# A change to a kernel

A Trainium2 kernel in Tile. Each change is traced through the code before it is run; then its result is given, and at the end why.

## The inputs

From the reference program:

~~~python
kernel_name = 'mk_adj_resnorm_d2_adj_512_050c91'
_drawn_inputs = setup_inputs
def setup_inputs(seed: int = 0):
    np.random.seed(seed)
    _w = jnp.asarray
    def _rec_inputs():
        import jax
        import jax.numpy as jnp
        _gk = jax.random.key(seed)
        x = -0.0002928 + 1 * jax.random.normal(jax.random.fold_in(_gk, 1), (3327, 512), jnp.float32)
        _a = jax.random.bernoulli(jax.random.fold_in(_gk, 2), 0.00961827, (3327, 3327))
        _af = _a.astype(jnp.float32)
        adj = _af
        return x, adj
    x, adj = _rec_inputs()
    def _L0_gnn_setup():
        import jax, jax.numpy as jnp
        import numpy as np
        N = 8192
        D = 512
        L = 2
        NEG_SLOPE = 0.01
        def _gat_layer(x, W, adj):
            proj = x @ W
            Wh, Ws = jnp.split(proj, 2, axis=-1)
            scores = Wh @ Ws.T
            a = jax.nn.softmax(scores, axis=-1) * adj
            out = a @ Wh
            out = out + x
            return jax.nn.leaky_relu(out, NEG_SLOPE)
        key = jax.random.key(seed)
        k1, k2, k3 = jax.random.split(key, 3)
        inputs = jax.random.normal(k1, (N, D), dtype=jnp.float32)
        adj = jax.random.randint(k2, (N, N), 0, 2).astype(jnp.float32)
        W_stack = jax.random.normal(k3, (L, D, 2 * D), dtype=jnp.float32) * (1.0 / np.sqrt(D))
        return {'inputs': inputs, 'adj': adj, 'W_stack': W_stack}
    _L0_gnn_all = _L0_gnn_setup()
    _L0_gnn_in = {k: v for k, v in _L0_gnn_all.items() if k in ('W_stack', )}
    del _L0_gnn_all
    def _L1_gnn_setup():
        import jax, jax.numpy as jnp
        import numpy as np
        def _bin_sign(v):
            return jnp.sign(v)
        def _bin_sign_z(v):
            return jnp.maximum(jnp.sign(v), 0.0)
        key = jax.random.key(seed)
        k1, k2, k3 = jax.random.split(key, 3)
        N, D_IN, D_OUT = (8192, 512, 512)
        x = jax.random.normal(k1, (N, D_IN), dtype=jnp.float32)
        support = jax.random.uniform(k2, (N, N), dtype=jnp.float32)
        weight = jax.random.normal(k3, (D_OUT, D_IN), dtype=jnp.float32)
        return {'x': x, 'support': support, 'weight': weight}
    _L1_gnn_all = _L1_gnn_setup()
    _L1_gnn_in = {k: v for k, v in _L1_gnn_all.items() if k in ('weight', )}
    del _L1_gnn_all
    return {
        "x": x,
        "adj": adj,
        "L0_gnn_W_stack": _L0_gnn_in["W_stack"],
        "L1_gnn_weight": _L1_gnn_in["weight"],
    }
def setup_inputs(seed=0):
    import zlib
    import numpy as np
    out = dict(_drawn_inputs(seed))
    spreads = {}
    factors = {}
    for name, (base, spread) in spreads.items():
        noise = np.random.default_rng([zlib.crc32(name.encode()), seed]).standard_normal(out[name].shape)
        drawn = base * np.exp(spread * noise) if base else spread * noise
        out[name] = jnp.asarray(drawn.astype(out[name].dtype))
    for name, factor in factors.items():
        out[name] = (out[name] * factor).astype(out[name].dtype)
    return out
~~~

## The kernel

This version passes the check below. Parts that the changes do not touch are left out, as marked.

~~~python
from contextlib import ExitStack
import concourse.bass as bass
import concourse.tile as tile
from concourse import mybir
from concourse.bass import ts
from concourse.masks import make_identity
from concourse._compat import with_exitstack
F32 = mybir.dt.float32
F16 = mybir.dt.float16
F8 = mybir.dt.float8e4
BF16 = mybir.dt.bfloat16
I32 = mybir.dt.int32
AF = mybir.ActivationFunctionType
ALU = mybir.AluOpType
AX = mybir.AxisListType
PSUM = bass.MemoryType.PSUM
P = 128
CT = 4
CW = CT * P
B = 32
HW = CW // 2
NEG_SLOPE = 0.01
EPS = 1e-5
FAR = -1e30
# ... lines 25 to 33 left out
):
    nc = tc.nc
    N, D = x.shape
    L = w_stack.shape[0]
    KD = D // P
    HD = D // 2
    NT = -(-N // P)
    NC = -(-NT // CT)
    NQ = NT // 2
    assert NT % 2 == 0 and D == 4 * P
    def rows(t):
        return min(P, N - t * P)
    def tiles_of(c):
        return range(c * CT, min(NT, (c + 1) * CT))
    def halves_of(c):
        return [g for g in (2 * c, 2 * c + 1) if g < NQ]
    def half_tiles(g):
        return (2 * g, 2 * g + 1)
    def half_cols(g):
        return g * HW, min(HW, N - g * HW)
    keep = ctx.enter_context(tc.tile_pool(name="keep", bufs=1))
    ring = ctx.enter_context(tc.tile_pool(name="ring", bufs=2))
    ops = ctx.enter_context(tc.tile_pool(name="ops", bufs=2))
    small = ctx.enter_context(tc.tile_pool(name="small", bufs=4))
    ps_ch = ctx.enter_context(tc.tile_pool(name="ps_ch", bufs=3, space=PSUM))
    ps_acc = ctx.enter_context(tc.tile_pool(name="ps_acc", bufs=4, space=PSUM))
    ps_tr = ctx.enter_context(tc.tile_pool(name="ps_tr", bufs=1, space=PSUM))
    LOOK = 2 * NQ + 4
    SBUFS = LOOK + 3
    def slot(shape, dtype, name):
        return ring.tile(shape, dtype, tag="s", bufs=SBUFS, name=name)
    ident = keep.tile([P, P], F32, name="ident")
    make_identity(nc, ident)
    ident_h = keep.tile([P, P], BF16, name="ident_h")
    nc.vector.tensor_copy(ident_h, ident)
    eps = keep.tile([P, 1], F32, name="eps")
    nc.vector.memset(eps, EPS)
    mv = keep.tile([P, NT, 2], F32, name="mv")
    nc.vector.memset(mv, 1.0)
    rstd = keep.tile([P, NT], F32, name="rstd")
    cnt = keep.tile([P, NQ * NQ], F16, name="cnt")
    nc.vector.memset(cnt, 0.0)
    pad = P - rows(NT - 1)
    there = keep.tile([P, 2], F32, name="there")
    nc.vector.reduce_sum(there[:, 0:1], ident[:, : P - pad], axis=AX.X)
    nc.vector.tensor_scalar(there[:, 1:2], there[:, 0:1], -1.0, -FAR, ALU.add, ALU.mult)
    wh = [keep.tile([P, 3, HD], F32, name=f"wh{q}") for q in range(NQ)]
# ... lines 81 to 89 left out
    def load_rows(eng, dst, src, r):
        cut = r - r % 16
        engines = eng if isinstance(eng, tuple) else (eng,)
        if cut:
            engines[0].dma_start(out=dst[:cut], in_=src[:cut])
        if cut < r:
            engines[-1].dma_start(out=dst[cut:r], in_=src[cut:r])
    def load_laid(eng, dst, src, n):
        full = n // B
        cut = (n - full * B) // 16 * 16
        for a in range(P // B):
            if full:
                eng.dma_start(
                    out=dst[ts(a, B), :full],
                    in_=src[: full * B, ts(a, P)].rearrange("(r v) f -> v r f", v=B),
                )
            for lo, hi in ((0, cut), (cut, n - full * B)):
                if lo < hi:
                    eng.dma_start(
                        out=dst[a * B + lo : a * B + hi, full],
                        in_=src[full * B + lo : full * B + hi, ts(a, P)],
                    )
    def w_rows_of(l, h, k):
        return w_stack[l, :, ts(h, D)].rearrange("(p k) n -> k p n", k=KD)[k]
    def copy_out(n, dst, src):
        if n % 2:
            nc.scalar.copy(dst, src)
        else:
            nc.vector.tensor_copy(dst, src)
    S1, S2, A11, A12, A21, A22, S3, S4 = range(8)
    B11, B21, B22, T4, T1, T2, T3 = range(7)
    def seven(lane, name, multiply, c11, c12, c21, c22, w=HW):
        pool, tag = lane
        bank, held = {}, {}
        def product(i, b, start):
            if start:
                bank[b] = pool.tile([P, HW], F32, tag=tag, name=f"p{b}_{name}")[:, :w]
            multiply(i, bank[b], start)
        def copied(i, b):
            if not held:
                two = slot([P, 2, HW], F32, f"h0_{name}"), slot([P, 2, HW], F32, f"h1_{name}")
                held.update(zip(("p1", "p5", "u2", "u3"), (t[:, e] for t in two for e in (0, 1))))
                held.update({n: t[:, :w] for n, t in held.items()})
            nc.scalar.copy(held[i], bank[b])
        def add(to, a, b):
            nc.vector.tensor_tensor(to, a, b, ALU.add)
        return [
            lambda: (product(1, "Z", True), copied("p1", "Z")),
            lambda: (product(2, "X", True), add(c11, bank["X"], held["p1"])),
            lambda: (product(6, "Z", False), copied("u2", "Z")),
            lambda: (product(5, "Y", True), copied("p5", "Y")),
            lambda: (product(7, "Z", False), copied("u3", "Z"),
                     add(c22, held["p5"], held["u3"])),
            lambda: (product(3, "Y", False), add(c12, bank["Y"], held["u2"])),
            lambda: (product(4, "Z", False), nc.scalar.copy(c21, bank["Z"])),
        ]
    LEFT = dict(zip(range(1, 8), (A11, A12, S4, A22, S1, S2, S3)))
    RIGHT = dict(zip(range(1, 8), (B11, B21, B22, T4, T1, T2, T3)))
    def sums_of(op, *four, eng=nc.vector):
        return [lambda e=e, kind=kind: eng.tensor_tensor(*e, kind) for e, kind in zip(four, op)]
    def left_sums(a11, a12, a21, a22, s1, s2, s3, s4):
        return sums_of(
            (ALU.add, ALU.subtract, ALU.subtract, ALU.subtract),
            (s1, a21, a22), (s2, s1, a11), (s3, a11, a21), (s4, a12, s2),
        )
    def right_sums(b11, b12, b21, b22, t1, t2, t3, t4):
        return sums_of(
            (ALU.subtract,) * 4, (t1, b12, b11), (t2, b22, t1), (t3, b22, b12), (t4, b21, t2)
        )
    def weave(*lists):
        at = [
            ((i + 0.5) / len(part), n, do)
            for n, part in enumerate(lists) for i, do in enumerate(part)
        ]
        for _, _, do in sorted(at, key=lambda e: e[:2]):
            do()
# ... lines 166 to 169 left out
    ROWS = NC - 2
    def turn_x(xT, a, xt):
        nc.vector.transpose(
            xT[:, :, ts(a, P)].rearrange("p k (r v) -> p r k v", v=B),
            xt.rearrange("p r (u k) -> p r k u", u=B),
        )
    def load_w(l, h, tiles=range(KD)):
        for k in tiles:
            w_rows[l, h, k] = slot([P, D], F32, f"w{h}_{l}_{k}")
            nc.sync.dma_start(out=w_rows[l, h, k], in_=w_rows_of(l, h, k))
    def part_w(l, h, k, to):
        nc.scalar.copy(
            to.rearrange("p (e c) -> p e c", c=P),
            w_rows.pop((l, h, k)).rearrange("p (c e) -> p e c", e=KD),
        )
    def left(lo, hi, sums):
        of = {A11: lo[:, :, :HD], A12: hi[:, :, :HD], A21: lo[:, :, HD:], A22: hi[:, :, HD:]}
        of.update({i: sums[:, e] for e, i in enumerate((S1, S2, S3, S4))})
        return of
    def left_w(of):
        return left_sums(*(of[i] for i in (A11, A12, A21, A22, S1, S2, S3, S4)))
    def width(c):
        return HW if len(halves_of(c)) == 2 else P
    def right_x(c, xT, t):
        w = width(c)
        lo, hi = xT[:, 0:2], xT[:, 2:4]
        of = {B11: lo[:, :, :w], B21: hi[:, :, :w], B22: hi[:, :, w : 2 * w]}
        of.update({i: e[:, :, :w] for i, e in zip((T1, T2, T3, T4), t)})
        return of, right_sums(
            of[B11], lo[:, :, w : 2 * w], *(of[i] for i in (B21, B22, T1, T2, T3, T4))
        )
    def load_xs(l, c, q):
        if len(halves_of(c)) == 2:
            groups = (S1, 4), (A22, 3)
        else:
            groups = (A11, 4),
        for i, (a, n) in enumerate(groups):
            t = ops.tile([P, 4 - i, 2, P], F32, tag=f"xs{i}", name=f"xs{i}_{l}_{c}_{q}")
            nc.sync.dma_start(out=t[:, :n], in_=xs_d[l][q][:, a : a + n])
            for e in range(n):
                xs[l, c, q, a + e] = t[:, e]
    def load_values(l, q, b12):
        nc.sync.dma_start(out=wh[q][:, 0], in_=wh_d[l][2 * q][:, :HD])
        nc.sync.dma_start(
            out=wh[q][:, 1:3], in_=wh_d[l][2 * q + 1].rearrange("p (a n) -> p a n", a=2)
        )
        nc.sync.dma_start(out=b12, in_=wh_d[l][2 * q][:, HD:])
    def project(l, pre):
        src = x if l == 0 else x1_d
        xTs, rows_of, of_x = {}, {}, {}
        def load_x(c):
            if c >= NC:
                return
            for t in tiles_of(c):
                some = src[t * P : t * P + rows(t), :]
                if c == 0:
                    xt = slot([P, D], F32, f"xr_{l}_{t}")
                    load_rows(nc.sync, xt, some, rows(t))
                else:
                    xt = slot([P, P // B, P], F32, f"xr_{l}_{t}")
                    if rows(t) < P:
                        nc.gpsimd.memset(xt[:, rows(t) // B :], 0.0)
                    load_laid(nc.sync, xt, some, rows(t))
                rows_of.setdefault(c, []).append(xt)
        def transpose_first(lane):
            pool, tag = lane
            xTs[0] = pre.tile([P, KD, CW], F32, tag="xT", bufs=2, name=f"xT_{l}_0")
            pts = [pool.tile([P, CW], F32, tag=tag, name=f"pxt_{l}_{k}") for k in range(KD)]
            xts = [t.rearrange("r (p k) -> r k p", k=KD) for t in rows_of[0]]
            for a in range(CT):
                for k in range(KD):
                    nc.tensor.transpose(pts[k][:, ts(a, P)], xts[a][:, k], ident)
            for k in range(KD):
                copy_out(k, xTs[0][:, k], pts[k])
                part_w(l, 1, k, m[:, k])
        def transpose_x(c, a):
            if a == 0:
                xTs[c] = pre.tile([P, KD, CW], F32, tag="xT", bufs=2, name=f"xT_{l}_{c}")
            turn_x(xTs[c], a, rows_of[c][a])
        def sums_x(c):
            if c < 2 or c == NC - 1:
                t = [slot([P, 2, HW], F32, f"xt_{l}_{c}_{i}") for i in range(4)]
            else:
                if "one" not in spare:
                    spare["one"] = ops.tile([P, 2, HW], F32, tag="xs1", name=f"xt_{l}")
                units = [spare_of[l][:, 2 * i : 2 * i + 2] for i in range(7)] + [spare["one"]]
                t = units[:4] if c % 2 == 0 else units[4:]
            of_x[c], do = right_x(c, xTs[c], t)
            return do
        spare = {}
        wa = pre.tile([P, KD, D], F32, tag="wa", bufs=1, name=f"wa_{l}")
        m = pre.tile([P, KD, D], F32, tag="m", bufs=1, name=f"wb_{l}")
        asum = pre.tile([P, 4, 2, HD], F32, tag="msum", bufs=1, name=f"wasum_{l}")
        if l == 0:
# ... lines 264 to 266 left out
            spare_of[l] = ops.tile([P, 14, HW], F32, tag="gs", name=f"spare_{l}")
            wsum_of[l] = ops.tile([P, 4, 2, HD], F32, tag="gs", name=f"wbsum_{l}")
            wb_of[l] = m[:, 0:2], m[:, 2:4]
        else:
            xTs[0] = x_first[l]
            of_x[0] = sums_first[l]
# ... lines 273 to 276 left out
        def products(c, name, of_w):
            w = width(c)
            n = len(halves_of(c))
            made = [slot([P, 2, HW], F32, f"{name}_{l}_{c}_{i}") for i in range(2 * n)]
            blocks = made if n == 2 else [
                t[:, :, i * P : (i + 1) * P] for t in made for i in range(2)
            ]
            of = of_x[c]
            def multiply(et):
                def go(i, bank, start):
                    for k in range(2):
                        nc.tensor.matmul(
                            bank, of_w[LEFT[i]][:, k, ts(et, P)], of[RIGHT[i]][:, k],
                            start=(start and k == 0), stop=(k == 1), skip_group_check=True,
                        )
                return go
# ... lines 293 to 297 left out
        def keys(q, lo, hi):
            s12 = slot([P, 2, 2, P], F32, f"s12_{l}_{q}")
            s34 = slot([P, 2, 2, P], F32, f"s34_{l}_{q}")
            raw = [b[:, :, ts(i, P)] for i in range(2) for b in (lo, hi)]
            a11, a12, a21, a22 = raw
            to = xs_d[l][q]
            def out(i, n, t):
                nc.gpsimd.dma_start(out=to[:, i : i + n] if n > 1 else to[:, i], in_=t)
            one, two, three, four = left_sums(
                a11, a12, a21, a22, s12[:, 0], s12[:, 1], s34[:, 0], s34[:, 1]
# ... lines 308 to 312 left out
        def queries(c, made):
            def out(i, t):
                nc.gpsimd.dma_start(out=gs_d[l][c][:, i], in_=t)
            if len(made) == 1:
                return [lambda: [out(i, t) for i, t in zip((B11, B21), made[0])]]
            (b11, b21), (b12, b22) = made
# ... lines 319 to 325 left out
        def turn_rows(t, lo, hi):
            wr = pre.tile([P, P // B, P], F32, tag="wr", bufs=3, name=f"wr_{l}_{t}")
            to = wr.rearrange("p r (u k) -> p r k u", u=B)
            for side, half in enumerate((lo, hi)):
                nc.vector.transpose(
                    to[:, :, 2 * side : 2 * side + 2],
                    half[:, :, ts(t % 2, P)].rearrange("p k (r v) -> p r k v", v=B),
                )
            def store(eng):
                for a in range(P // B):
                    eng.dma_start(
                        out=wh_d[l][t][:, ts(a, P)].rearrange("(r v) f -> v r f", v=B),
                        in_=wr[ts(a, B)],
                    )
            turned.append(store)
        def store_rows(eng=nc.sync):
            while turned:
                turned.pop(0)(eng)
        def begin_values(q):
            rows34[q] = slot([P, 2, HD], F32, f"t34_{l}_{q}")
            load_values(l, q, rows34[q][:, 0])
        def sum_values(q):
            t12, t34 = slot([P, 2, HD], F32, f"t12_{l}_{q}"), rows34.pop(q)
            for do in right_sums(
                wh[q][:, 0], t34[:, 0], wh[q][:, 1], wh[q][:, 2],
                t12[:, 0], t12[:, 1], t34[:, 0], t34[:, 1],
            ):
                do()
            nc.gpsimd.dma_start(out=ws_d[l][q][:, 0:2], in_=t12)
            nc.gpsimd.dma_start(out=ws_d[l][q][:, 2:4], in_=t34)
        rows34, turned = {}, []
        weights = [lambda k=k: part_w(l, 0, k, wa[:, k]) for k in range(KD)] + left_w(of_a)
        if l == 0:
# ... lines 359 to 362 left out
            weights = [b[2], t[2], b[3], t[3]] + weights
        else:
            weights += [
                lambda e=e: nc.scalar.copy(m[:, 2 * e : 2 * e + 2], wb_of[l][e]) for e in range(2)
            ]
        rest = []
        for c in range(NC):
            new = range(len(tiles_of(c + 1))) if c + 1 < NC else ()
            chains, made = products(c, "wsT", of_b if c or l == 0 else first_b)
            turns = [lambda a=a: transpose_x(c + 1, a) for a in new[:2]]
            if c == 0:
# ... lines 374 to 392 left out
            if c == NC - 2:
                gs_of[l] = ops.tile([P, 7, 2, HW], F32, tag="gs", name=f"gs_{l}_0")
# ... lines 395 to 398 left out
        for do in rest:
            do() if do is not store_rows else do(nc.gpsimd)
    bw = []
    def binary_weight(k, wt):
        neg = ring.tile([P, D], BF16, tag="xr", name=f"neg_w_{k}")
        nc.vector.tensor_scalar(neg, wt, 0.0, None, ALU.is_lt)
        sg = keep.tile([P, D], BF16, name=f"bw_{k}")
        nc.vector.scalar_tensor_tensor(sg, wt, 0.0, neg, ALU.is_gt, ALU.subtract)
        bw.append(sg)
    def attention(l, att):
# ... lines 409 to 414 left out
        WS = 3
        def load_gs(c, i):
            if i == 0:
                gs[c] = ops.tile([P, 7, 2, HW], F32, tag="gs", bufs=2, name=f"gs_{l}_{c}")
            if i <= (T3 if len(halves_of(c)) == 2 else B21):
                nc.sync.dma_start(out=gs[c][:, i], in_=gs_d[l][c][:, i])
        def product(c, q, bank, a, b, start):
            if start:
                ch[bank] = ps_ch.tile([P, HW], F32, tag="ch", name=f"p{bank}_{l}_{c}_{q}")
            for k in range(2):
                nc.tensor.matmul(
                    ch[bank], xs[l, c, q, a][:, k], gs[c][:, b, k],
                    start=(start and k == 0), stop=(k == 1), skip_group_check=True,
                )
        def scores(c, q, s):
# ... lines 430 to 435 left out
            def copied(name, bank):
                ch[name] = att.tile([P, HW], F32, tag=name, bufs=1, name=f"{name}_{l}_{c}_{q}")
                nc.scalar.copy(ch[name], ch[bank])
            def z1():
                product(c, q, "Z", A11, B11, True)
                copied("p1", "Z")
            def x2():
                product(c, q, "X", A12, B21, True)
            def add11():
                nc.vector.tensor_tensor(c11, ch["X"], ch["p1"], ALU.add)
            def z6():
                product(c, q, "Z", S2, T2, False)
                copied("u2", "Z")
            def y5():
                product(c, q, "Y", S1, T1, True)
                copied("p5", "Y")
            def z7():
                product(c, q, "Z", S3, T3, False)
                copied("u3", "Z")
            def add22():
                nc.vector.tensor_tensor(c22, ch["p5"], ch["u3"], ALU.add)
            def y3():
                product(c, q, "Y", S4, B22, False)
            def add12():
                nc.vector.tensor_tensor(c12, ch["Y"], ch["u2"], ALU.add)
            def z4():
                product(c, q, "Z", A22, T4, False)
                nc.scalar.copy(c21, ch["Z"])
            def direct(a, k):
                product(c, q, "D", (A11, A12, A21, A22)[2 * a + k], (B11, B21)[k], k == 0)
                if k:
                    nc.scalar.copy(lo[:, a], ch["D"])
            def maximum(i):
                t = sc[i, q]
                if q == NQ - 1 and pad:
                    nc.vector.tensor_scalar(
                        t[:, 1], t[:, 1], there[:, 0:1], there[:, 1:2], ALU.mult, ALU.add
                    )
                if q == 1:
                    top[i] = att.tile([P, 2, HW], F32, tag=f"top{i % 2}", bufs=1,
                                      name=f"top_{l}_{i}")
                    nc.vector.tensor_tensor(top[i], sc[i, 0], t, ALU.max)
                elif q > 1:
                    nc.vector.tensor_tensor(top[i], top[i], t, ALU.max)
            if s == 1:
                after.append((-0.05, lambda: maximum(mine[0])))
                if q == NQ - 1:
                    after.extend(column_max(mine[0]))
                    for i in mine[1:]:
                        for n, (_, do) in zip((2, 2, 3, 4), column_max(i)):
                            early.setdefault(v + n, []).append((0.68, do))
            if len(mine) == 1:
                return [(0.2, lambda: direct(s, 0)), (0.6, lambda: direct(s, 1))]
            if s == 0:
                return [(0.06, z1), (0.31, x2), (0.45, add11), (0.56, z6), (0.81, y5)]
            return [
                (0.02, z7), (0.2, add22), (0.35, y3), (0.5, add12), (0.68, z4),
                (0.62, lambda: maximum(mine[-1])),
            ]
        def column_max(g):
            w = HW // B
            part = small.tile([P, w], F32, tag="mxq", bufs=1, name=f"mxq_{l}_{g}")
            quad = small.tile([P, P // B, w], F32, tag="mx4", bufs=1, name=f"mx4_{l}_{g}")
            whole = small.tile([P, w], F32, tag="mx", bufs=1, name=f"mx_{l}_{g}")
            t = top[g]
            def fold():
                nc.vector.tensor_tensor(t[:, 0], t[:, 0], t[:, 1], ALU.max)
            def turn():
                nc.vector.transpose(t[:, 1], t[:, 0])
                nc.vector.reduce_max(
                    part, t[:, 1].rearrange("p (r u) -> p r u", u=B), axis=AX.X
                )
            def across():
                for a in range(P // B):
                    nc.vector.tensor_copy(quad[:B, a], part[ts(a, B)])
                nc.vector.reduce_max(
                    whole[:B], quad[:B].rearrange("p a r -> p r a"), axis=AX.X
                )
                for a in range(1, P // B):
                    nc.vector.tensor_copy(whole[ts(a, B)], whole[:B])
            def back():
                off[g] = att.tile([P, 1, HW], F32, tag=f"off{g % 2}", bufs=1,
                                  name=f"off_{l}_{g}")
                nc.vector.transpose(
                    off[g][:, 0].rearrange("p (r u) -> p r u", u=B),
                    whole.unsqueeze(2).to_broadcast([P, w, B]),
                )
                if half_cols(g)[1] < HW:
                    nc.vector.memset(off[g][:, 0, half_cols(g)[1] :], -FAR)
            return [(-0.04, fold), (0.2, turn), (0.5, across), (0.7, back)]
        def load_adj(g, q):
            i0, n = half_cols(g)
            at = att.tile([P, 2, HW], F32, tag="adj", bufs=4, name=f"adj_{l}_{g}_{q}")
            adj[g, q] = at
            def some(j, m, w=HW):
                k = j * N + i0
                if k + m * N <= N * N:
                    return adjT.rearrange("j i -> (j i)")[k : k + m * N].rearrange(
                        "(j i) -> j i", i=N
                    )[:, :w]
                return adjT[j : j + m, i0 : i0 + w]
# ... lines 537 to 551 left out
        def shift(g, q):
            s = sc[g, q]
            nc.vector.tensor_tensor(s, s, off[g].to_broadcast([P, 2, HW]), ALU.subtract)
        def exponential(g, q):
            if q == 0:
                total[g] = att.tile([P, 2, HW], F32, tag="total", name=f"total_{l}_{g}")
                nc.scalar.activation(total[g], sc[g, q], AF.Exp)
            nc.scalar.activation(sc[g, q], sc[g, q], AF.Exp)
        def running(g, q):
            if q > 0:
                nc.vector.tensor_tensor(total[g], total[g], sc[g, q], ALU.add)
        def masked(g, q):
            s = sc[g, q]
            nc.vector.tensor_tensor(s, s, adj[g, q], ALU.mult)
            sums(g, q, s)
        def halved(g, q):
            at, t = adj[g, q], adj[g, q, "b"]
            nc.scalar.copy(t[:, 0:2], at[:, :, :P], saturate=False)
            nc.scalar.copy(t[:, 2], at[:, 1, P:], saturate=False)
        def halved_sums(g, q):
            at = adj[g, q]
            t = adj[g, q, "b"] = att.tile(
                [P, 7, P], F8, tag="adj_b", bufs=3, name=f"ab_{l}_{g}_{q}"
            )
            a11, a21, a12, a22 = (at[:, k, ts(i, P)] for k in range(2) for i in range(2))
            s1, s2, s3, s4 = (t[:, i] for i in range(3, 7))
            for to, a, b, op in (
                (s1, a21, a22, ALU.add), (s2, s1, a11, ALU.subtract),
                (s3, a11, a21, ALU.subtract), (s4, a12, s2, ALU.subtract),
            ):
                nc.vector.tensor_tensor(to, a, b, op, saturate=False)
        def keep_blocks(g, q):
            nc.gpsimd.dma_start(out=adj_d[g][:, q], in_=adj.pop((g, q, "b")))
        def exact(g, q):
            at = adj.pop((g, q))
            i = g * NQ + q
            nc.vector.scalar_tensor_tensor(
                at, at, 0.0, at, ALU.is_gt, ALU.not_equal, accum_out=cnt[:, i : i + 1],
            )
        def sums(g, q, s):
            t = att.tile([P, 3, P], F32, tag="as", bufs=3, name=f"as_{l}_{g}_{q}")
            a11, a21, a12, a22 = s[:, 0, :P], s[:, 0, P:], s[:, 1, :P], s[:, 1, P:]
            s2, s3, s4 = (t[:, i] for i in range(3))
            nc.gpsimd.tensor_tensor(s3, a11, a21, ALU.subtract)
            nc.gpsimd.tensor_tensor(a21, a21, a22, ALU.add)
            nc.gpsimd.tensor_tensor(s2, a21, a11, ALU.subtract)
            nc.gpsimd.tensor_tensor(s4, a12, s2, ALU.subtract)
            asum[g, q] = a11, a12, s2, s3, a21, s4, a22
        def load_ws(g, q):
            t = att.tile([P, 4, HD], F32, tag="ws", bufs=WS, name=f"ws_{l}_{g}_{q}")
            nc.sync.dma_start(out=t, in_=ws_d[l][q])
            ws[g, q] = t
        def values(g, q):
            sc.pop((g, q))
            a = asum.pop((g, q))
            t = ws.pop((g, q))
            w = wh[q]
            b = w[:, 0], w[:, 1], t[:, 1], t[:, 2], t[:, 0], w[:, 2], t[:, 3]
            if q == 0:
                acc[g] = [
                    ps_acc.tile([P, 2, HD], F32, tag="acc", name=f"acc_{l}_{g}_{i}")
                    for i in range(4)
                ]
            def one(i):
                nc.tensor.matmul(
                    acc[g][i // 2][:, i % 2], a[i], b[i],
                    start=(q == 0 and i % 2 == 0), stop=(q == NQ - 1), skip_group_check=True,
                )
            got = [((i + 0.5) / 7, lambda i=i: one(i)) for i in range(7)]
# ... lines 621 to 626 left out
        def take_out(g, i):
            def s(name):
                out_[name] = att.tile([P, HD], F32, tag=f"o{name}", bufs=1,
                                      name=f"o{name}_{l}_{g}")
                return out_[name]
            if i == 1:
                out_[g] = [
                    ring.tile([P, D], F32, tag="h", name=f"h_{l}_{t}") for t in half_tiles(g)
                ]
            lo, hi = (out_.get(g) or (None, None))
            if i == 1:
                nc.scalar.copy(s("p1"), acc[g][0][:, 0])
                nc.vector.tensor_tensor(lo[:, :HD], acc[g][0][:, 1], out_["p1"], ALU.add)
            elif i == 3:
                nc.vector.tensor_tensor(s("u2"), acc[g][1][:, 0], out_["p1"], ALU.add)
                nc.vector.tensor_tensor(s("u3"), acc[g][1][:, 1], out_["u2"], ALU.add)
            elif i == 5:
                c12 = lo[:, HD:]
                nc.vector.tensor_tensor(c12, acc[g][2][:, 0], out_["u2"], ALU.add)
                nc.vector.tensor_tensor(hi[:, HD:], acc[g][2][:, 0], out_["u3"], ALU.add)
                nc.vector.tensor_tensor(c12, acc[g][2][:, 1], c12, ALU.add)
            elif i == 6:
                nc.vector.tensor_tensor(hi[:, :HD], acc[g][3][:, 0], out_["u3"], ALU.add)
        def finish(g):
            sm = total[g][:, 0]
            nc.gpsimd.tensor_tensor(sm, sm, total[g][:, 1], ALU.add)
            pz = ps_tr.tile([P, 2, P], F32, tag="tr", name=f"pz_{l}_{g}")
            rz = small.tile([P, 2], F32, tag="rz", name=f"rz_{l}_{g}")
# ... lines 655 to 657 left out
            def norm():
                for i in range(2):
                    nc.tensor.transpose(pz[:, i], sm[:, ts(i, P)], ident)
                nc.vector.reduce_sum(rz, pz, axis=AX.X)
                nc.vector.reciprocal(rz, rz)
            def fetch(i):
                t = mine[i]
                span = slice(t * P, t * P + rows(t))
                for name, src in (("xres", x1_d), ("x0", x)) if last else (("xres", x),):
                    xr = ring.tile([P, D], F32, tag="xr", name=f"{name}_{l}_{t}")
                    load_rows(nc.sync, xr, src[span, :], rows(t))
                    held[i, name] = xr
            def residual(i):
# ... lines 671 to 679 left out
                if last:
                    nc.vector.tensor_tensor(hh[:r], hh[:r], held[i, "x0"][:r], ALU.add)
                load_rows(nc.gpsimd, h_d[span, :] if last else x1_d[span, :], hh, r)
            def sign(i):
                t, hh = mine[i], hs[i]
                r = rows(t)
                st = small.tile([P, 6], F32, tag="bn", name=f"bn_{t}")
                nc.vector.bn_stats(st[:r], hh[:r])
                nc.vector.bn_aggr(mv[:r, t, :], st[:r])
                ba = held[i] = att.tile([P, D], BF16, tag="ba", bufs=1, name=f"ba_{t}")
                nc.vector.tensor_scalar(ba[:r], hh[:r], mv[:r, t, 0:1], None, ALU.is_gt)
                if g < NQ - 2:
                    nc.gpsimd.dma_start(out=ba_d[t], in_=ba)
            def lay(i):
                bt = held[i] = ring.tile([P, P // B, P], BF16, tag="xr", name=f"bt_{mine[i]}")
                load_laid(nc.sync, bt, ba_d[mine[i]], P)
            def turn(i):
                r = rows(mine[i])
                if g < NQ - 2:
                    bt = held[i]
                    held[i] = att.tile([P, KD, P], BF16, tag="baT", bufs=1,
# ... lines 701 to 707 left out
                pt = ps_tr.tile([P, KD, P], BF16, tag="tr", name=f"pbt_{mine[i]}")
                for k in range(KD):
                    nc.tensor.transpose(pt[:, k, :r], by_tile[:r, k], ident_h[:r, :r])
                held[i] = att.tile([P, KD, P], BF16, tag="baT", bufs=1, name=f"baT_{mine[i]}")
                nc.scalar.copy(held[i][:, :, :r], pt[:, :, :r])
            def linear(i):
                t = mine[i]
                r = rows(t)
                pw = ps_tr.tile([P, D], F32, tag="tr", name=f"pxw_{t}")
# ... lines 717 to 720 left out
                if g >= NQ - 2:
                    nc.scalar.copy(xw[t][:r], pw[:r])
                    return
                xh = att.tile([P, D], F16, tag="ba", bufs=1, name=f"xwh_{t}")
                nc.scalar.copy(xh[:r], pw[:r])
                load_rows(nc.gpsimd, xw_d[t], xh, r)
            fetch(0)
            if not last:
                return [norm, lambda: residual(0), lambda: fetch(1), lambda: None,
                        lambda: residual(1)]
            free = [] if g == NQ - 1 else [lambda: None]
            if g < NQ - 2:
                return [
                    norm, lambda: residual(0), lambda: sign(0), lambda: lay(0), lambda: None,
                    lambda: (turn(0), fetch(1)), lambda: linear(0), lambda: residual(1),
                    lambda: sign(1), lambda: lay(1), lambda: None, lambda: turn(1),
                    lambda: linear(1),
                ]
            return [
                *(free if g == NQ - 2 else []), norm, lambda: residual(0), lambda: (sign(0), fetch(1)), *free,
                lambda: turn(0), lambda: linear(0), lambda: residual(1), lambda: sign(1), *free,
                lambda: turn(1), lambda: linear(1),
            ]
        def begin_values(q):
            t = ws["new", q] = att.tile([P, 4, HD], F32, tag="ws", bufs=WS, name=f"wn_{l}_{q}")
            load_values(l, q, t[:, 2])
        def sum_values(q):
            t = ws.pop(("new", q))
            for do in right_sums(
                wh[q][:, 0], t[:, 2], wh[q][:, 1], wh[q][:, 2], *(t[:, i] for i in range(4))
            ):
                do()
            nc.gpsimd.dma_start(out=ws_d[l][q], in_=t)
# ... lines 754 to 758 left out
        if last:
            wts = {}
            def load_weight(k):
                wts[k] = ring.tile([P, D], F32, tag="h", name=f"wT_{k}")
                nc.sync.dma_start(out=wts[k], in_=weightT.rearrange("(p k) n -> k p n", k=KD)[k])
# ... lines 764 to 768 left out
        else:
            end = len(ahead) - LOOK
            parts, laid, n = [], [], len(steps)
            def place(v, at, do):
                early.setdefault(v, []).append((at, do))
            def begin_w():
                spare_of[l + 1] = ops.tile([P, 14, HW], F32, tag="gs", name=f"spare_{l + 1}")
                wsum_of[l + 1] = ops.tile([P, 4, 2, HD], F32, tag="gs", name=f"wbsum_{l + 1}")
                wb_of[l + 1] = [
                    ops.tile([P, 2, D], F32, tag="xs0", name=f"wb{e}_{l + 1}") for e in range(2)
                ]
                x_first[l + 1] = spare_of[l + 1][:, : 2 * KD].rearrange(
                    "p (k a) w -> p k (a w)", k=KD
                )
            def load_first(a):
                laid.append(slot([P, P // B, P], F32, f"xr_{l + 1}_{a}"))
                load_laid(nc.sync, laid[-1], x1_d[ts(a, P), :], P)
            def sums_of_first():
                t = [slot([P, 2, HW], F32, f"xt_{l + 1}_0_{i}") for i in range(4)]
                sums_first[l + 1], do = right_x(0, x_first[l + 1], t)
                parts.extend(do)
# ... lines 790 to 806 left out
            for i in range(4):
                place(n - 3 + i // 2, 0.6 + i % 2 / 10, lambda: parts.pop(0)())
        first = NQ * (NQ - 3) - 4
        mine = [i for i, e in enumerate(steps) if e[1] % L == l]
        late = [i for i in mine if i >= first][::-1]
        alone = list(range(11 - LOOK, -2, 2))
        room = [i for i, e in enumerate(steps[:first]) if e[1] % L != l and 3 <= e[1] < 10]
        places = alone + [
            room[n * len(room) // (len(late) - len(alone))] for n in range(len(late) - len(alone))
        ]
        blocks = {i: steps[i] for i in mine if i < first}
        blocks.update({i: steps[j] for i, j in zip(places, late)})
        later, after = [], []
        first_products = NQ * NQ - EARLY
        for v in range(-LOOK - 4, len(steps)):
            u = v + LOOK
            if 0 <= v + WS - 1 < len(steps):
                load_ws(*steps[v + WS - 1])
            if 0 <= v + 4 < len(steps):
                load_adj(*steps[v + 4])
            if v + 4 in blocks and (v + 4 < 0 or blocks[v + 4] != steps[v + 4]):
                load_adj(*blocks[v + 4])
            if 4 <= u + 2 < len(ahead):
                c, q, h = ahead[u + 2]
                if h == 0:
                    load_xs(l, c, q)
            c, i = divmod(u - 7, 2 * NQ)
            if 0 <= c < NC - 1 and i % 2 == 0 and i // 2 < 7:
                load_gs(c + 1, i // 2)
            work, after = after, []
            if 0 <= v + 3 < len(steps):
                s3 = steps[v + 3]
                work += [(0.0, lambda: shift(*s3)), (0.12, lambda: exponential(*s3))]
            if 0 <= v + 2 < len(steps):
                s2 = steps[v + 2]
                work += [(0.01, lambda: running(*s2)), (0.4, lambda: masked(*s2))]
            if v + 2 in blocks:
                of = blocks[v + 2]
                work += [
                    (0.6, lambda: halved_sums(*of)), (0.62, lambda: exact(*of)),
                    (0.61, lambda: halved(*of)),
                ]
                after.append((0.5, lambda of=of: keep_blocks(*of)))
            if later:
                work += [(0.7, later.pop(0))]
            if 0 <= u < len(ahead):
                work += scores(*ahead[u])
            if v >= 0:
                work += values(*steps[v])
            work += early.get(v, [])
            if last and 0 <= v - first_products < EARLY:
                p = v - first_products
                work += [(0.5, lambda i=i: aggregate(0, 0, p, i)) for i in BANKS[0]]
            for _, do in sorted(work, key=lambda e: e[0]):
                do()
            if v >= 0 and steps[v][1] == NQ - 1:
                later += finish(steps[v][0])
            if last:
                load_products(v)
        if not last:
            for do in later:
                do()
            return
        fill = [
            (g, b, p, i) for g, b in ((0, 1), (0, 2), (1, 0), (1, 1), (1, 2), (1, 3))
            for p in range(EARLY) for i in BANKS[b]
        ]
        for e, (n, do) in enumerate(zip((4, 16, 44, 8, 10, 12, 12, 8, 7), later)):
            do()
            if e == 6:
                product_sums(EARLY)
            for e in fill[:n]:
                aggregate(*e)
            fill = fill[n:]
        for e in fill:
            aggregate(*e)
        finale(att)
    JL = 2
    NS = -(-NQ // JL)
    EARLY = NQ - 2
    XH = NT // 2
    BANKS = (0, 1), (2, 3), (4, 5), (6,)
    BLOCKS = 0, 1, 4, 5, 3, 6, 2
    xw, xw_tiles, xt, ah, po = {}, [], {}, {}, {}
    def load_products(v):
        first = NQ * (NQ - 3), NQ * NQ - 16
        if v in first:
            xh = ops.tile([P, XH, D], F16, tag="gs", name=f"xw_{len(xw_tiles)}")
            xw_tiles.append(xh)
            for a in range(XH):
                xw[len(xw)] = xh[:, a]
        if v == first[1] and rows(NT - 1) < P:
            nc.gpsimd.memset(xw[NT - 1], 0.0)
        for t in range(2 * NQ - 4):
            g, i = divmod(t, 2)
            made = (g + 1) * NQ - 1 + (7, 13)[i]
            if v == max(made + 3, first[t // XH] + t % XH):
                nc.sync.dma_start(out=xw[t], in_=xw_d[t])
        p = v - NQ * (NQ - 1) - 2
        if 0 <= p < EARLY:
            product_sums(p)
        n = v - NQ * NQ + 3 * NS
        if 0 <= n < 3 * NS:
            load_aggregate(*divmod(n, NS))
    def product_sums(p):
        x1, x2 = xw[2 * p], xw[2 * p + 1]
        xt[p] = wh[p].bitcast(F16).rearrange("p a n -> p (a n)")[:, : 4 * HD].rearrange(
            "p (i n) -> p i n", i=4
        )
        for do in right_sums(
            x1[:, :HD], x1[:, HD:], x2[:, :HD], x2[:, HD:], *(xt[p][:, i] for i in range(4))
        ):
            do()
    def load_aggregate(g, s):
        n = min(JL, NQ - s * JL)
        t = slot([P, JL, 7, P], F8, f"ahl_{g}_{s}")
        nc.sync.dma_start(out=t[:, :n], in_=adj_d[g][:, s * JL : s * JL + n])
        for p in range(n):
            ah[g, s * JL + p] = t[:, p]
    def aggregate(g, b, p, i):
        if p == 0 and (i == BANKS[b][0] or (g, i) == (NQ - 1, 5)):
            pool, tag = (ps_acc, "acc") if g % 2 else (ps_ch, "ch") if b < 3 else (ps_tr, "tr")
            if g == NQ - 1 and i == 5:
                (pool, tag), b = (ps_acc, "acc"), 4
            po[g, b] = pool.tile([P, 2, HD], F32, tag=tag, name=f"agg_{g}_{b}")
        x1, x2, t = xw[2 * p], xw[2 * p + 1], xt.get(p)
        if i < 2:
            of = (x1, x2)[i][:, :HD]
        else:
            of = (t[:, 1], t[:, 2], t[:, 0], x2[:, HD:], t[:, 3])[i - 2]
        own = (g, i) == (NQ - 1, 5)
        nc.tensor.matmul(
            po[g, 4 if own else b][:, i % 2], ah[g, p][:, BLOCKS[i]], of,
            start=(p == 0 and (own or i % 2 == 0)), stop=(p == NQ - 1), skip_group_check=True,
        )
    def finale(att):
        g0 = NQ - 1
        c_of, h_of, tmp, out_of = {}, {}, {}, {}
        nmean = small.tile([P, NT], F32, tag="nmean", bufs=1, name="nmean")
        bad = small.tile([P, 1], F32, tag="bad", bufs=1, name="bad")
        flag = small.tile([1, 1], F32, tag="flag", bufs=1, name="flag")
        flag_i = small.tile([1, 1], I32, tag="flag_i", bufs=1, name="flag_i")
        def constants():
            nc.scalar.activation(rstd, mv[:, :, 1], AF.Sqrt, bias=eps)
            nc.vector.reciprocal(rstd, rstd)
            nc.vector.tensor_scalar(nmean, mv[:, :, 0], -1.0, None, ALU.mult)
        def load_h(g):
            for t in half_tiles(g):
                h = h_of[t] = att.tile([P, D], F32, tag="adj", bufs=4, name=f"ho_{t}")
                load_rows(nc.sync, h, h_d[t * P : t * P + rows(t), :], rows(t))
        def standard(t):
            h = h_of[t][: rows(t)]
            r = rows(t)
            nc.scalar.activation(h, h, AF.Identity, bias=nmean[:r, t : t + 1])
            nc.scalar.activation(h, h, AF.Identity, scale=rstd[:r, t : t + 1])
        def take_out(g, b):
            def s(name):
                tmp[name] = att.tile([P, HD], F32, tag=f"o{name}", bufs=1, name=f"a{name}_{g}")
                return tmp[name]
            if b == 0:
                c_of[g] = [ring.tile([P, D], F32, tag="h", name=f"c_{t}") for t in half_tiles(g)]
            lo, hi = c_of[g]
            k = po[g, b]
            if b == 0:
                nc.scalar.copy(s("p1"), k[:, 0])
                nc.vector.tensor_tensor(lo[:, :HD], k[:, 1], tmp["p1"], ALU.add)
            elif b == 1:
                nc.vector.tensor_tensor(s("u2"), k[:, 0], tmp["p1"], ALU.add)
                nc.vector.tensor_tensor(s("u3"), k[:, 1], tmp["u2"], ALU.add)
            elif b == 2:
                c12 = lo[:, HD:]
                nc.vector.tensor_tensor(c12, k[:, 0], tmp["u2"], ALU.add)
                nc.vector.tensor_tensor(c12, k[:, 1], c12, ALU.add)
                nc.vector.tensor_tensor(hi[:, HD:], k[:, 0], tmp["u3"], ALU.add)
            else:
                nc.vector.tensor_tensor(hi[:, :HD], k[:, 0], tmp["u3"], ALU.add)
        def moments(t, c, tag=""):
            r = rows(t)
            h = h_of[t][:r]
            nc.vector.scalar_tensor_tensor(h, c[:r], 0.0, h, ALU.max, ALU.add)
            st = small.tile([P, 6], F32, tag="bn", name=f"bo{tag}_{t}")
            nc.vector.bn_stats(st[:r], h)
            m2 = small.tile([P, 2], F32, tag="mv2", name=f"mo{tag}_{t}")
            nc.vector.bn_aggr(m2[:r], st[:r])
            rs = small.tile([P, 1], F32, tag="rs", name=f"rs{tag}_{t}")
            nc.scalar.activation(rs[:r], m2[:r, 1:2], AF.Sqrt, bias=eps[:r])
            out_of[t] = m2, rs
        def scaled(t, *engines):
            r = rows(t)
            h = h_of[t][:r]
            m2, rs = out_of[t]
            nc.vector.reciprocal(rs[:r], rs[:r])
            nc.vector.tensor_scalar(h, h, m2[:r, 0:1], rs[:r], ALU.subtract, ALU.mult)
            load_rows(engines, out[t * P : t * P + r, :], h, r)
        def check():
            pb = ps_tr.tile([1, P], F32, tag="tr", name="pbad")
            nc.tensor.transpose(pb, bad, ident)
            nc.vector.reduce_max(flag, pb, axis=AX.X)
            nc.vector.tensor_copy(flag_i, flag)
        product_sums(NQ - 1)
        constants()
        load_h(0)
        for g in range(NQ):
            todo = [
                (b, p, i) for b in range(4) for p in range(NQ) for i in BANKS[b]
                if g > 1 or (g, b) == (0, 3) or p >= EARLY
            ]
            if g == NQ - 1:
# ... lines 1015 to 1017 left out
            work = [
                ((n + 0.5) / len(todo), lambda e=e: aggregate(g, *e))
                for n, e in enumerate(todo)
            ]
            done = {b: (n + 1) / len(todo) for n, (b, p, i) in enumerate(todo)}
            t1, t2 = half_tiles(g)
            if g + 3 < NQ:
# ... lines 1025 to 1041 left out
            if g > 0:
                u1, u2 = half_tiles(g - 1)
                work += [
                    (0.05, lambda: take_out(g - 1, 3)),
                    (0.12 if g == NQ - 1 else 0.08, lambda: scaled(u1, nc.gpsimd)),
                    (0.1, lambda: moments(u2, c_of[g - 1][1])),
                    (0.2, lambda: scaled(u2, nc.gpsimd)),
                ]
            for _, do in sorted(work, key=lambda e: e[0]):
                do()
        inexact = nc.values_load(flag_i[0:1, 0:1], min_val=0, max_val=2 * CW)
        with tc.If(inexact < 1) as cmp:
            t1, t2 = half_tiles(g0)
            lo, hi = 0, 1
            st = small.tile([P, 2, 6], F32, tag="be", bufs=1, name="be")
            def half(side):
                h = h_of[t1][:, ts(side, HD)]
                nc.vector.scalar_tensor_tensor(
                    h, c_of[g0][0][:, ts(side, HD)], 0.0, h, ALU.max, ALU.add
                )
                nc.vector.bn_stats(st[:, side], h)
            def both():
                m2 = small.tile([P, 2], F32, tag="mv2", name="me")
                nc.vector.bn_aggr(m2, st)
                rs = small.tile([P, 1], F32, tag="rs", name="re")
                nc.scalar.activation(rs, m2[:, 1:2], AF.Sqrt, bias=eps)
                out_of[t1] = m2, rs
# ... lines 1069 to 1071 left out
            c1, c2 = c_of[g0]
            nc.vector.tensor_tensor(c2[:, :HD], po[g0, 3][:, 0], tmp["u3"], ALU.add)
            nc.vector.tensor_tensor(c2[:, HD:], po[g0, 2][:, 0], tmp["u3"], ALU.add)
            moments(t2, c2, "e")
            nc.vector.tensor_tensor(c1[:, HD:], po[g0, 2][:, 0], tmp["u2"], ALU.add)
            r = rows(t2)
            m2, rs = out_of[t2]
            nm = small.tile([P, 1], F32, tag="nm", bufs=1, name="nm")
            nc.vector.tensor_scalar(nm[:r], m2[:r, 0:1], -1.0, None, ALU.mult)
            nc.vector.reciprocal(rs[:r], rs[:r])
            h = h_of[t2][:r]
            nc.scalar.activation(h, h, AF.Identity, bias=nm[:r])
            nc.scalar.activation(h, h, AF.Identity, scale=rs[:r])
            load_rows((nc.sync, nc.gpsimd), out[t2 * P : t2 * P + r, :], h, r)
            nc.vector.tensor_tensor(c1[:, HD:], po[g0, 4][:, 1], c1[:, HD:], ALU.add)
            half(hi)
            both()
            scaled(t1, nc.sync)
        with cmp.Else():
            for t in range(NT):
                r = rows(t)
                pf = ps_acc.tile([P, D], F32, tag="acc", name=f"aggf_{t}")
                for j in range(NT):
# ... lines 1095 to 1099 left out
                    xf = slot([P, D], F32, f"xwf_{t}_{j}")
                    nc.vector.tensor_copy(xf[: rows(j)], xw[j][: rows(j)])
                    nc.tensor.matmul(
                        pf[:r], at[: rows(j), :r], xf[: rows(j)],
                        start=(j == 0), stop=(j == NT - 1),
                    )
                h = h_of[t] = att.tile([P, D], F32, tag="adj", bufs=4, name=f"hf_{t}")
# ... lines 1107 to 1110 left out
    for l in range(L):
        with tc.tile_pool(name=f"pre{l}", bufs=1, reuse_waits="tile") as pre:
            with tc.manual_schedule():
                project(l, pre)
        with tc.tile_pool(name=f"att{l}", bufs=2, reuse_waits="tile") as att:
            with tc.manual_schedule():
                attention(l, att)
_OUTS = [((3327, 512), "float32")]
def kernel(**inputs):
# ... lines 1120 to 1132 left out
    for name, a in laid.items():
        a = _np.ascontiguousarray(a)
        arrays[f"in_{name}_dram"] = a
        args.append(nc.dram_tensor(f"in_{name}_dram", a.shape, _mybir.dt.from_np(a.dtype), kind="ExternalInput").ap())
    for i, (shape, dtype) in enumerate(_OUTS):
        dt = _mybir.dt.from_np(_np.dtype(dtype))
        args.append(nc.dram_tensor(f"out_{i}_dram", shape, dt, kind="ExternalOutput").ap())
# ... lines 1140 to 1144 left out
~~~

## The check

Each version is built for the chip and then run in the instruction-level simulator with its race detector on. The run must end, and the outputs must be finite and agree with the reference within bounds. A version can fail by a data race, a semaphore race, a deadlock, NaN or inf, wrong values, a read of memory that it has not written, or a refusal by the build. The simulator fills memory that was never written with NaN and refuses most reads of bytes that still belong to an earlier tile. Tile gives a tile its slot at its first write; tiles of one tag take their slots in the order in which the code first writes them, while other ready work may be reordered; a deadlock over slots is found when the kernel is built.

## Change 1, to the kernel above

~~~diff
--- before.py
+++ after.py
@@ -862,7 +862,7 @@
             if v >= 0 and steps[v][1] == NQ - 1:
                 later += finish(steps[v][0])
             if last:
-                load_products(v)
+                load_products(v, att)
         if not last:
             for do in later:
                 do()
@@ -883,12 +883,13 @@
         finale(att)
     JL = 2
     NS = -(-NQ // JL)
+    SOON = 5
     EARLY = NQ - 2
     XH = NT // 2
     BANKS = (0, 1), (2, 3), (4, 5), (6,)
     BLOCKS = 0, 1, 4, 5, 3, 6, 2
     xw, xw_tiles, xt, ah, po = {}, [], {}, {}, {}
-    def load_products(v):
+    def load_products(v, att):
         first = NQ * (NQ - 3), NQ * NQ - 16
         if v in first:
             xh = ops.tile([P, XH, D], F16, tag="gs", name=f"xw_{len(xw_tiles)}")
@@ -903,18 +904,30 @@
             if v == max(made + 3, first[t // XH] + t % XH):
                 nc.sync.dma_start(out=xw[t], in_=xw_d[t])
         p = v - NQ * (NQ - 1) - 2
-        if 0 <= p < EARLY:
+        if SOON <= p < EARLY:
             product_sums(p)
+        p, odd = divmod(v - first[0] - XH, 2)
+        if 0 <= p < SOON and not odd:
+            product_sums(p, att)
         n = v - NQ * NQ + 3 * NS
         if 0 <= n < 3 * NS:
             load_aggregate(*divmod(n, NS))
-    def product_sums(p):
+    def product_sums(p, att=None):
         x1, x2 = xw[2 * p], xw[2 * p + 1]
-        xt[p] = wh[p].bitcast(F16).rearrange("p a n -> p (a n)")[:, : 4 * HD].rearrange(
-            "p (i n) -> p i n", i=4
-        )
+        if p < SOON:
+            tags = (("xs1",), ("xs1",), ("top1",), ("p1", "u2"), ("p5", "u3"))[p]
+            n = 4 // len(tags)
+            xt[p] = []
+            for tag in tags:
+                pool = ops if tag == "xs1" else att
+                t = pool.tile([P, n, HD], F16, tag=tag, bufs=2 if tag == "xs1" else 1,
+                              name=f"xsum_{p}_{tag}")
+                xt[p] += [t[:, i] for i in range(n)]
+        else:
+            t = wh[p].bitcast(F16).rearrange("p a n -> p (a n)")
+            xt[p] = [t[:, ts(i, HD)] for i in range(4)]
         for do in right_sums(
-            x1[:, :HD], x1[:, HD:], x2[:, :HD], x2[:, HD:], *(xt[p][:, i] for i in range(4))
+            x1[:, :HD], x1[:, HD:], x2[:, :HD], x2[:, HD:], *xt[p]
         ):
             do()
     def load_aggregate(g, s):
@@ -933,7 +946,7 @@
         if i < 2:
             of = (x1, x2)[i][:, :HD]
         else:
-            of = (t[:, 1], t[:, 2], t[:, 0], x2[:, HD:], t[:, 3])[i - 2]
+            of = (t[1], t[2], t[0], x2[:, HD:], t[3])[i - 2]
         own = (g, i) == (NQ - 1, 5)
         nc.tensor.matmul(
             po[g, 4 if own else b][:, i % 2], ah[g, p][:, BLOCKS[i]], of,
~~~

### Trace

**Step 1. The hunks, in order.** Sizes: N=3327, P=128, NT=26, NC=7, NQ=13, HD=HW=256, LOOK=30, EARLY=11, XH=13.
- Hunk 1: the call becomes `load_products(v, att)`, which brings the attention pool into scope.
- Hunk 2: `SOON = 5` is added, and `load_products` gains a parameter.
- Hunk 3: the old trigger keeps only p=5..10. A new trigger on `divmod(v - first[0] - XH, 2)` runs p=0..4. In `product_sums`, p<5 takes tiles from tags `xs1` (ops), `top1`, `p1`, `u2`, `p5`, `u3` (att), while other p keep `wh[p]`. `xt[p]` becomes a list of four pieces.
- Hunk 4: `aggregate` indexes that list: `t[1], t[2], t[0], t[3]`.

**Step 2. Names and scopes.** `SOON` is assigned in the outer body before the `for l in range(L)` loop calls `attention`, so the closures find it. The other calls are `product_sums(EARLY)` with p=11 and `product_sums(NQ - 1)` with p=12. Both omit `att`. Since 11 and 12 are not below 5, neither reaches `att.tile`. The rebinding of `p` in `load_products` comes after its first use, and `n` is computed from `v`. Every name resolves.

**Step 3. When does each sum run, and is its source loaded?** `first` is (130, 153). The new trigger is v−143: p=0 at v=143, p=1 at 145, p=2 at 147, p=3 at 149, p=4 at 151. Even steps between are skipped by `not odd`. Negative values floor to a negative p and fail `0 <= p`.

The sources are xw[0..9]. Loads run at `max(made + 3, first[t // XH] + t % XH)`. For t=0, made=19, so v=130. For t=9 (g=4, i=1), made=64+13=77, so v=139. For t=12, made=97, so v=142. Thus p=0 at 143 reads xw[0] and xw[1], issued at 130 and 131; p=4 at 151 reads xw[8] and xw[9], issued at 138 and 139.

Issue is not completion on a DMA queue; the Trainium skill's DMA page makes the full completion semaphore the only proof of landing. Tile sees a RAW dependence here on the same tile's slices and emits that wait. The suspicion of reading unloaded bytes closes on those dates.

The old trigger gives p=5 at v=158+5=163 and p=10 at 168. No p is skipped: 0..4 new, 5..10 old, 11 and 12 after the loop.

**Step 4. Do the tiles fit their tags?** A piece is 256 F16, or 512 bytes. With n=4 the tile is 2048 bytes. `xs1` was `[P, 4 - i, 2, P]` at i=1, that is 3·2·128·4=3072 bytes. `top1` was `[P, 2, HW]` F32, 2048 bytes. With n=2 the tile is 1024 bytes, and `p1`, `u2`, `p5`, `u3` were `[P, HW]` F32, 1024 bytes. Nothing grows. The `bufs` also agree: 2 for `xs1` (the ops default), 1 for the rest.

**Step 5. Is `xs1` still live at v=143?** `load_xs` takes `xs1` only when `len(halves_of(c)) == 2`. For c=6, `halves_of` gives only 12, so `groups = (A11, 4),` uses `xs0` alone. The `ahead` definition is left out; `divmod(u - 7, 2 * NQ)` and the triple `c, q, h` fit 26 entries per c. Then the last `xs1` tile is c=5, q=12, loaded at u=152, v=122, and last read by scores at u=154 and 155, v=124 and 125.

The two slots hold q=11 and q=12. p=0 takes the older, p=1 the newer, and no later `xs1` tile is printed for this layer. `direct` for c=6 uses A11, A12, A21, A22 (indices 2..5), all in `xs0`. The slots' readers are all emitted before v=143, so the slot wait looks back only and cannot form a cycle.

**Step 6. Is `top1` live at v=147?** `tag=f"top{i % 2}"`: the last half 12 uses `top0`; half 11 is the last `top1`. Its scores end at u=155, v=125, where `maximum(mine[-1])` is emitted at 0.62. `column_max(11)` is placed at v+2, v+2, v+3, v+4, or 127, 127, 128, 129. Only `fold` and `turn` touch `top`, both at 127. `back` writes `off`, another tag. By v=147 nothing printed reads `top[11]` again.

**Step 7. Are `p1`, `u2`, `p5`, `u3` live at 149 and 151?** `copied` allocates them inside the seven-product form only. For c=6 the single-half branch returns two `direct` calls, which copy straight to `lo[:, a]`. So their last readers are `add22` and `add12` for c=5, q=12, at v=125. Does `take_out` collide later? Its tags are `f"o{name}"`, hence `op1`, `ou2`, `ou3`, in both attention and finale. These are different slots. p=3 uses `p1` then `u2`; p=4 uses `p5` then `u3`, each requested once.

**Step 8. Do the new tiles survive to their readers?** `aggregate` reads `xt[p]` through the last g of `finale(att)`, which is called inside `attention` while `att` is open. `ops` is open for the whole kernel. The finale's printed att tags are `adj` and `o…`, so no printed later tile takes the slots. The printed part of the If and Else branches does not read `xt`.

**Step 9. Are the values mapped as before?** `right_sums(..., *xt[p])` writes t1..t4 to pieces 0..3. For p=3 that is p1[0], p1[1], u2[0], u2[1]. t2 reads t1 and t4 reads t2, both written earlier in the same sequence; the Vector page warns that a same-engine read-after-write needs a semaphore, and Tile's RAW tracking supplies it. `aggregate` takes t2, t3, t1, B22, t4 for i=2..6, as before. In the `wh` branch, `t[:, ts(i, HD)]` covers elements 256i to 256i+255 of the flattened F16 view, identical to the old four-way rearrangement. Operands remain F16 in SBUF, all starting at partition 0, legal for VectorE and for the moving operand.

**Step 10. Is any sum read before it is made?** In the loop, aggregates at v=158..168 use only `BANKS[0]`, i=0 and 1, so `xt` is not read. `fill` with i≥2 runs after the loop, when p=0..10 exist. Its pairs stop at p=10.

**Step 11. Forecast.** No fault emerged. The riskiest new access is the p=0 write into an `xs1` slot at v=143; it is closed by `groups = (A11, 4),`, which keeps c=6 off that tag. What remains is a use of these tags in an omitted line. The version should pass.

Verdict before the run: it passes the check (chance of passing: 90 in 100).

### Result

The version passed the check. It also gave the right result on a Trainium2 chip.

## Why change 1 passed

A near version deadlocked:

~~~text
DeadlockException: Deadlock detected!
Tile xsum_2_19585 (needed by I-19586, InstTensorTensor from kernel.py::149) is waiting for a slot of tag 'xs0' of pool 'ops' (bufs=2); all of that tag's slots are held by xs0_1_6_12_19553, xsum_0_19447.
If the tiles on a line above must be live at the same time, raise bufs= for their tag or give some of them another tag.
  line 1150, in kernel: with _tile.TileContext(nc) as tc:
~~~

From that version to this one (the hunks that bear on the fault; 3 others are left out):

~~~diff
--- before.py
+++ after.py
@@ -904,26 +905,28 @@
                 nc.sync.dma_start(out=xw[t], in_=xw_d[t])
         p = v - NQ * (NQ - 1) - 2
-        if XH // 2 <= p < EARLY:
+        if SOON <= p < EARLY:
             product_sums(p)
-        p, odd = divmod(v - first[0] - XH - 1, 2)
-        if 0 <= p < XH // 2 and not odd:
-            product_sums(p)
+        p, odd = divmod(v - first[0] - XH, 2)
+        if 0 <= p < SOON and not odd:
+            product_sums(p, att)
         n = v - NQ * NQ + 3 * NS
         if 0 <= n < 3 * NS:
             load_aggregate(*divmod(n, NS))
-    def product_sums(p):
+    def product_sums(p, att=None):
         x1, x2 = xw[2 * p], xw[2 * p + 1]
-        if p < 4:
-            if p % 2 == 0:
-                room[0] = ops.tile([P, 2, 4, HD], F16, tag="xs0", name=f"xsum_{p}")
-            xt[p] = room[0][:, p % 2]
-        elif p < XH // 2:
-            xt[p] = ops.tile([P, 4, HD], F16, tag="xs1", name=f"xsum_{p}")
+        if p < SOON:
+            tags = (("xs1",), ("xs1",), ("top1",), ("p1", "u2"), ("p5", "u3"))[p]
+            n = 4 // len(tags)
+            xt[p] = []
+            for tag in tags:
+                pool = ops if tag == "xs1" else att
+                t = pool.tile([P, n, HD], F16, tag=tag, bufs=2 if tag == "xs1" else 1,
+                              name=f"xsum_{p}_{tag}")
+                xt[p] += [t[:, i] for i in range(n)]
         else:
-            xt[p] = wh[p].bitcast(F16).rearrange("p a n -> p (a n)")[:, : 4 * HD].rearrange(
-                "p (i n) -> p i n", i=4
-            )
+            t = wh[p].bitcast(F16).rearrange("p a n -> p (a n)")
+            xt[p] = [t[:, ts(i, HD)] for i in range(4)]
         for do in right_sums(
-            x1[:, :HD], x1[:, HD:], x2[:, :HD], x2[:, HD:], *(xt[p][:, i] for i in range(4))
+            x1[:, :HD], x1[:, HD:], x2[:, :HD], x2[:, HD:], *xt[p]
         ):
             do()
~~~

The place most likely to break was the home of the early sums: their slots are safest when already free for good, because the sums are kept until the finale and a reader still to come can close a cycle. `tags = (("xs1",), ("xs1",), ("top1",), ("p1", "u2"), ("p5", "u3"))[p]` keeps that right. The first two sums are written at v=143 and 145. The last `xs1` readers stand at v=125, since c=6 loads only `groups = (A11, 4),` into `xs0`. The att tags also have their last printed score readers by v=127.

The near version used `tag="xs0"` for p<4. There xsum_0 came at v=144 and xsum_2 at v=148. The load of `xs0_1_6_12` also stands at v=148, before `load_products`, and its readers stand at u=180 and 181, that is v=150 and 151. The message names exactly `xs0_1_6_12` and `xsum_0` as the holders; xsum_0 keeps its slot for the finale.

The rest of the cycle is likely, not printed: values at v=151 precede the last `direct` on TensorE and need `masked` from v=149, which VectorE's order puts behind xsum_2.

The rule comes from the message: a tile waits while all `bufs` slots of its tag are held. The code shows that `xs0` had a reader still to come, while the new tags had none.

The trace in hindsight. The forecast was right. Step 5 decided it, with `groups = (A11, 4),` and the last `xs1` reads at v=125; steps 6 and 7 did the same for the att tags.

Step 7 is false in "So their last readers are `add22` and `add12`": `p1` is read by `add11`, placed in the `s == 0` list, so at v=124. `add22` reads `p5` and `u3`, and `add12` reads `u2`, at v=125. In truth `p1` is free one step earlier, which changes nothing.

Step 5 is false where it has `xs1` read at u=154, v=124. The `xs1` tile holds A22, S3 and S4 (`(A22, 3)`), which only `z4`, `z7` and `y3` of the `s == 1` list read, at u=155, v=125; the `s == 0` products read A11, A12, S2 and S1 from `xs0`. The last date, v=125, stands, so the conclusion holds.

Step 5 inferred the layout of `ahead`, whose definition is left out; the message's `xs0_1_6_12` agrees that c=6, q=12 uses `xs0`. The passed check settles the doubt about these tags in omitted lines on the simulator, and the chip's right result supports it there.

To carry over. When long-lived tiles are moved into the slots of another tag, date that tag's last load and last reader against each new first write; a reader still to come, as with `xs0` here, can close a cycle.
